# A change to a kernel

A Trainium2 kernel in Tile for eight cores. Each change is traced through the code before it is run; then its result is given, and at the end why.

## The inputs

From the reference program:

~~~python
kernel_name = 'mk_vit_tower_d1_tok_img1024_r4_d5178e'
~~~

The reference program's inputs, by name, type and shape, before any split over the cores:

~~~text
x: bfloat16 [4, 512, 256, 4]
L0_tok_weight: bfloat16 [256, 4]
L0_tok_weighted_sum: bfloat16 [256, 256]
L0_attn_qkv_w: bfloat16 [768, 256]
L0_attn_qkv_b: bfloat16 [768]
L0_attn_rpb: bfloat16 [16, 25]
L0_attn_proj_w: bfloat16 [256, 256]
L0_attn_proj_b: bfloat16 [256]
L0_ffn_controller: bfloat16 [256, 32, 4]
L0_ffn_f1: bfloat16 [256, 32, 4, 32]
L0_ffn_bias: bfloat16 [32, 4, 32]
L0_ffn_f2: bfloat16 [32, 4, 32, 256]
~~~

## The kernel

This version passes the check below.

~~~python
import numpy as np
import ml_dtypes
import concourse.bass as bass
from concourse import mybir
from concourse.libnrt import PhysicalAddress, get_dma_mask_from_physical, logical_to_physical_core_id
BF = mybir.dt.bfloat16
F32 = mybir.dt.float32
ACT = mybir.ActivationFunctionType
ALU = mybir.AluOpType
AX = mybir.AxisListType
NEG = -30000.0
def input_shard_spec():
    return {"x": (("core_a", "core_b"), None, None, None)}
def _f(ap, dims):
    return bass.AP(ap.tensor, ap.offset, [list(ap.ap[0])] + [list(d) for d in dims])
def _consts():
    bf = ml_dtypes.bfloat16
    p = np.arange(128)
    ident = np.eye(128, dtype=np.float32)
    flip = np.zeros((128, 128), np.float32)
    flip[p, (p // 32) * 32 + 31 - p % 32] = 1
    sumw = (p[:, None] // 32 == np.arange(64)[None, :] // 16).astype(np.float32)
    hm = ((p[:, None] // 16) % 4 == np.arange(128)[None, :] // 32).astype(np.float32)
    ca = np.concatenate([ident, flip, sumw, hm], axis=1).astype(bf)
    esel = np.zeros((128, 8, 128), np.float32)
    for s in range(8):
        for q in range(128):
            esel[16 * s + 4 * (q // 32) + q % 4, s, q] = 1
    gmask = ((p % 32) // 4)[:, None] == np.arange(256)[None, :] // 32
    tie = np.tile(np.linspace(0.0, 1e-6, 32).astype(np.float32), 8)
    hi = tie.astype(bf).astype(np.float32)
    tl = np.zeros((128, 128), np.float32)
    tr = np.zeros((128, 256), np.float32)
    tl[0:2] = 1
    tr[0] = hi
    tr[1] = tie - hi
    fbc = np.zeros((128, 128), np.float32)
    oneh = np.zeros((128, 32, 8, 4), np.float32)
    for t in range(32):
        oneh[t, t] = 1
    for e in range(4):
        fbc[32 + e] = np.where(p // 32 == e, 0.0, -1e30)
        oneh[32 + e, :, :, e] = 1
    cb = np.concatenate([esel.reshape(128, 1024), gmask, tl, tr, oneh.reshape(128, 1024)], axis=1).astype(bf)
    m = np.zeros((2, 128, 3, 44), np.float32)
    q = 31 - p % 32
    kk = np.arange(44)
    inter = (kk[None, :] >= q[:, None]) & (kk[None, :] <= q[:, None] + 12)
    k0 = kk - 6
    ni = np.maximum(q - 6, 0)
    start = (k0[None, :] >= ni[:, None]) & (k0[None, :] <= ni[:, None] + 12)
    k1 = 480 - 6 + kk
    ni = np.minimum(480 + q - 6, 512 - 13)
    end = (k1[None, :] >= ni[:, None]) & (k1[None, :] <= ni[:, None] + 12)
    for half in range(2):
        vs = [inter if half else start, inter, end if half else inter]
        for v in range(3):
            m[half, :, v] = np.where(vs[v], 0.0, NEG)
    return ca, cb, m.reshape(256, 132).astype(bf), fbc.astype(bf)
def kernel(tc, ins, outs):
    nc = tc.nc
    ins = {k: v[:] for k, v in ins.items()}
    out = outs[0][:]
    ca_np, cb_np, msk_np, fbc_np = _consts()
    ca_d = nc.inline_tensor(ca_np, name="ca_d")
    cb_d = nc.inline_tensor(cb_np, name="cb_d")
    msk_d = nc.inline_tensor(msk_np, name="msk_d")
    fbc_d = nc.inline_tensor(fbc_np, name="fbc_d")
    zero_d = nc.inline_tensor(np.zeros((1, 150), ml_dtypes.bfloat16), name="zero_d")
    pad_d = nc.dram_tensor("rpbpad", (1, 550), BF)
    with (
        tc.sbuf_pool(name="sb", bufs=1) as sb,
        tc.psum_pool(name="ph", bufs=1) as php,
        tc.psum_pool(name="ps", bufs=5) as psw,
    ):
        def T(shape, name, dt=BF, **k):
            return sb.tile(shape, dt, name=name, **k)
        def ps(shape, dt=F32):
            return psw.tile(shape, dt, name="w", tag="w")
        x2 = ins["x"].rearrange("b h i d -> (b h) (i d)")
        xo = [T([128, 1024], f"xo{t}") for t in range(2)]
        xh = T([32, 1024], "xh")
        ws = T([128, 2, 256], "ws")
        w4 = T([128, 2, 4], "w4")
        ca = T([128, 448], "ca")
        cb = T([128, 2688], "cb")
        msk = T([128, 132], "msk")
        qkvw = T([128, 6, 256], "qkvw")
        qkvb = T([128, 768], "qkvb")
        pjw = T([128, 2, 256], "pjw")
        pjb = T([128, 256], "pjb")
        ctl = T([128, 2, 128], "ctl")
        f1 = [T([128, 4096], f"f1_{t}") for t in range(2)]
        f2 = [T([128, 16, 256], f"f2_{t}") for t in range(2)]
        fbx = T([128, 128], "fbx")
        bias0 = T([128, 4, 44], "bias0")
        ones = T([128, 288], "ones")
        junk = T([128, 512], "junk")
        eps = T([128, 1], "eps", F32)
        ve = [T([128, 5, 4, 4, 16], f"ve{t}") for t in range(2)]
        pz = [[T([128, 8, 64], f"pz{t}{r}") for r in range(2)] for t in range(2)]
        every = [T([128, 7, 256], f"every{t}") for t in range(2)]
        wbank = php.tile([128, 512], F32, name="wbank")
        def warm(n, cols=512):
            for _ in range(n):
                nc.tensor.matmul(wbank[:, 0:cols], lhsT=junk[:, 0:128], rhs=junk[:, 0:cols], start=True, stop=True)
        with tc.manual_schedule(engines={mybir.EngineType.PE, mybir.EngineType.Activation, mybir.EngineType.DVE, mybir.EngineType.Pool, mybir.EngineType.SP}):
            nc.vector.memset(junk[:], 0.0)
            nc.scalar.preload_act_table_set("natural_log_exp_and_others")
            nc.sync.dma_start(out=ca[:], in_=ca_d[:, :])
            nc.scalar.dma_start(out=w4[:], in_=ins["L0_tok_weight"].rearrange("(t p) d -> p t d", p=128))
            nc.scalar.dma_start(out=ws[:], in_=ins["L0_tok_weighted_sum"].rearrange("(t p) i -> p t i", p=128))
            nc.gpsimd.dma_start(out=pad_d[:, 75:475], in_=ins["L0_attn_rpb"].rearrange("h k -> (h k)").rearrange("(o k) -> o k", o=1))
            nc.gpsimd.dma_start(out=_f(pad_d[:, 0:1], [[475, 2], [1, 75]]), in_=_f(zero_d[:, 0:1], [[75, 2], [1, 75]]))
            pid = nc.sync.partition_id()
            half = nc.sync.snap(pid % 2)
            for t in range(2):
                nc.sync.dma_start(out=xo[t][:], in_=x2[bass.ds(half * 256 + t * 128, 128), :])
            nc.scalar.dma_start(out=xh[:], in_=x2[240:272, :])
            nc.sync.dma_start(out=qkvw[:], in_=ins["L0_attn_qkv_w"].rearrange("(t p) c -> p t c", p=128))
            nc.sync.dma_start(out=msk[:], in_=msk_d[bass.ds(half * 128, 128), :])
            for hp in range(4):
                nc.sync.dma_start(out=bias0[32 * hp:32 * hp + 32, :, :],
                                  in_=bass.AP(pad_d[:, :].tensor, hp * 25 + 50, [[1, 32], [100, 4], [1, 44]]))
            nc.sync.dma_start(out=pjw[:], in_=ins["L0_attn_proj_w"].rearrange("(t p) c -> p t c", p=128))
            nc.sync.dma_start(out=ctl[:], in_=ins["L0_ffn_controller"].rearrange("(t p) e s -> p t (e s)", p=128))
            nc.sync.dma_start(out=cb[:], in_=cb_d[:, :])
            nc.sync.dma_start(out=fbx[32:128, :], in_=fbc_d[32:128, :])
            nc.sync.dma_start(out=fbx[0:32, :], in_=ins["L0_ffn_bias"].rearrange("e s f -> (e s f)").rearrange("(t q) -> t q", q=128))
            f1d = ins["L0_ffn_f1"].rearrange("(t p) e s f -> p t (e s f)", p=128)
            f2d = ins["L0_ffn_f2"].rearrange("e s f d -> (e s f) d").rearrange("(t p) d -> p t d", p=128)
            for t in range(2):
                nc.sync.dma_start(out=f1[t][:], in_=f1d[:, t, :])
            for t in range(2):
                nc.sync.dma_start(out=f2[t][:], in_=f2d[:, 16 * t:16 * t + 16, :])
            warm(7)
            nc.vector.memset(eps[:], 1e-5)
            nc.vector.memset(ones[:], 0.0)
            nc.vector.memset(qkvb[:], 0.0)
            nc.vector.memset(pjb[:], 0.0)
            nc.vector.memset(ones[0:1, :], 1.0)
            nc.gpsimd.dma_start(out=qkvb[0:1, :], in_=ins["L0_attn_qkv_b"].rearrange("(o c) -> o c", o=1))
            nc.gpsimd.dma_start(out=pjb[0:1, :], in_=ins["L0_attn_proj_b"].rearrange("(o c) -> o c", o=1))
            for t in range(2):
                for r in range(2):
                    nc.gpsimd.memset(pz[t][r][:], 0.0)
            for t in range(2):
                nc.gpsimd.memset(ve[t][:], 0.0)
            bt = T([128, 2, 3, 2, 44], "bt")
            for r in range(2):
                for hf in range(2):
                    nc.gpsimd.tensor_tensor(out=bt[:, r, :, hf, :], in0=_f(bias0[:, 2 * hf + r, :], [[0, 3], [1, 44]]),
                                            in1=msk[:].rearrange("p (v k) -> p v k", v=3), op=ALU.add)
            ident = ca[:, 0:128]
            flip = ca[:, 128:256]
            sumw = ca[:, 256:320]
            esel = cb[:, 0:1024]
            gmask = cb[:, 1024:1280]
            tl = cb[:, 1280:1408]
            tr = cb[:, 1408:1664]
            oneh = cb[:, 1664:2688]
            def act(o, i, func=ACT.Copy, **k):
                nc.scalar.activation(out=o, in_=i, func=func, **k)
            def acopy(o, i):
                nc.scalar.copy(out=o, in_=i)
            def vcopy(o, i):
                nc.vector.tensor_copy(out=o, in_=i)
            h = [php.tile([128, 512], F32, name=f"h{t}") for t in range(2)]
            ht = [h[t][:, 0:256] for t in range(2)]
            w4f = T([128, 2, 4], "w4f", F32)
            wt = [T([128, 4, 256], f"wt{ih}") for ih in range(2)]
            xt = [T([128, 8, 128], f"xt{t}") for t in range(2)]
            xth = T([128, 8, 32], "xth")
            hn = [T([128, 256], f"hn{t}") for t in range(2)]
            hnh = T([32, 256], "hnh")
            rs1t = T([128, 2], "rs1t", F32)
            qkvt = T([128, 2, 768], "qkvt")
            pjt = T([128, 2, 256], "pjt")
            hnt = T([128, 2, 256], "hnt")
            hnth = T([128, 2, 64], "hnth")
            kt = T([128, 2, 288], "kt")
            qe = [T([128, 2, 4, 4, 32], f"qe{t}") for t in range(2)]
            xn = [T([128, 256], f"xn{t}") for t in range(2)]
            xnt = [T([128, 2, 128], f"xnt{t}") for t in range(2)]
            pmT = [T([128, 128], f"pmT{t}") for t in range(2)]
            pm = [T([128, 128], f"pm{t}") for t in range(2)]
            dt_ = T([128, 8, 2, 128], "dt_")
            pe = [T([128, 8, 128], f"pe{t}") for t in range(2)]
            fo = [T([128, 256], f"fo{t}") for t in range(2)]
            it = [T([128, 8, 32], f"it{k}") for k in range(4)]
            inter = [T([128, 2, 256], f"inter{k}") for k in range(4)]
            def mm(o, l, r, start, stop, **k):
                nc.tensor.matmul(o, lhsT=l, rhs=r, start=start, stop=stop, skip_group_check=True, **k)
            def vmul(o, i, sc):
                nc.vector.tensor_scalar(out=o, in0=i, scalar1=sc, scalar2=None, op0=ALU.mult)
            def vrelu(o, i):
                nc.vector.tensor_scalar(out=o, in0=i, scalar1=0.0, scalar2=None, op0=ALU.max)
            def ln_stats(src, np_):
                st = sb.tile([np_, 6], F32, name="st", bufs=4)
                nc.vector.bn_stats(out=st[:], in_=src)
                return st
            def ln_aggr(st, np_):
                mvv = sb.tile([np_, 2], F32, name="mvv", bufs=4)
                nc.vector.bn_aggr(out=mvv[:], in_=st[:])
                return mvv
            def ln_rstd(mvv, np_):
                rs = sb.tile([np_, 2], F32, name="rs", bufs=4)
                act(rs[:, 0:1], mvv[:, 1:2], ACT.Ln, bias=eps[0:np_, :])
                act(rs[:, 1:2], rs[:, 0:1], ACT.Exp, scale=-0.5)
                return rs
            def ln_norm(dst, src, mvv, rs):
                nc.vector.tensor_scalar(out=dst, in0=src, scalar1=mvv[:, 0:1], scalar2=rs[:, 1:2], op0=ALU.subtract, op1=ALU.mult)
            def proj_bias(t):
                mm(ht[t], ones[:, 0:128], pjb[:], False, False)
            def chunk(src, c):
                ih, d = divmod(c, 4)
                return _f(src[:, 512 * ih + d:512 * ih + d + 1], [[4, 128]])
            def tok(dst, xt_):
                for c in range(8):
                    mm(dst, xt_[:, c, :], wt[c // 4][:, c % 4, :], c == 0, c == 7)
            def xtrans(t, cg):
                pt = ps([128, 4, 128], BF)
                for c in range(4):
                    nc.tensor.transpose(out=pt[:, c, :], in_=chunk(xo[t][:], 4 * cg + c), identity=ident)
                (acopy if t and not cg else vcopy)(xt[t][:, 4 * cg:4 * cg + 4, :], pt[:])
            vcopy(w4f[:], w4[:])
            dgs = [T([128, 4, 128], f"dg{oh}") for oh in range(2)]
            for oh in range(2):
                for d in range(4):
                    vmul(dgs[oh][:, d, :], ident, w4f[:, oh, d:d + 1])
            def wprod(oh, ih):
                pw = ps([128, 4, 128])
                mm(pw[:].rearrange("p a b -> p (a b)"), ws[:, oh, 128 * ih:128 * ih + 128], dgs[oh][:].rearrange("p a b -> p (a b)"), True, True)
                (vcopy if (oh, ih) == (0, 1) else acopy)(wt[ih][:, :, 128 * oh:128 * oh + 128], pw[:])
            for oh in range(2):
                for ih in range(2):
                    wprod(oh, ih)
            def hn_t(t):
                pt = ps([128, 2, 128], BF)
                for ch in range(2):
                    nc.tensor.transpose(out=pt[:, ch, :], in_=hn[t][:, 128 * ch:128 * ch + 128], identity=ident)
                (vcopy if t else acopy)(hnt[:, :, 128 * t:128 * t + 128], pt[:])
            qss = [T([128, 2, 128], f"qs{t}") for t in range(2)]
            def qproj(t):
                pq = ps([128, 2, 128])
                for hf in range(2):
                    for ch in range(2):
                        mm(pq[:, hf, :], qkvt[:, ch, 128 * hf:128 * hf + 128], hnt[:, ch, 128 * t:128 * t + 128], ch == 0, False)
                    mm(pq[:, hf, :], qkvb[:, 128 * hf:128 * hf + 128], ones[:, 0:128], False, True)
                act(qss[t][:], pq[:], scale=0.25)
            def qmask(t):
                nc.vector.tensor_tensor(out=qe[t][:].rearrange("p f b h q -> p (f b) h q"), in0=_f(qss[t][:, 0, 0:1], [[32, 8], [0, 4], [1, 32]]),
                                        in1=_f(ca[:, 320:321], [[0, 8], [32, 4], [1, 32]]), op=ALU.mult)
            xtrans(0, 0)
            xtrans(0, 1)
            pt = ps([128, 8, 32], BF)
            for c in range(8):
                nc.tensor.transpose(out=pt[:, c, :], in_=chunk(xh[:], c), identity=ident[0:32, 0:32])
            acopy(xth[:], pt[:])
            xtrans(1, 0)
            xtrans(1, 1)
            def qkvw_t(ch):
                pt = ps([128, 768], BF)
                for r in range(6):
                    nc.tensor.transpose(out=pt[:, 128 * r:128 * r + 128], in_=qkvw[:, r, 128 * ch:128 * ch + 128], identity=ident)
                return pt
            def score_bias(t):
                ss = [ps([128, 8, 44]) for r in range(2)]
                for r in range(2):
                    for n, (v, b0, nb) in enumerate([(0, 0, 1), (1, 1, 3)] if t == 0 else [(1, 0, 3), (2, 3, 1)]):
                        mm(ss[r][:, 2 * b0:2 * (b0 + nb), :], flip, _f(bt[:, r, v], [[0, nb], [44, 2], [1, 44]]), n == 0, False)
                    sm[t, r] = [ss[r], None]
            sm = {}
            tok(ht[0], xt[0])
            pq0 = qkvw_t(0)
            st0 = ln_stats(ht[0], 128)
            acopy(qkvt[:, 0, 0:256], pq0[:, 0:256])
            mv0 = ln_aggr(st0, 128)
            tok(ht[1], xt[1])
            rs0 = ln_rstd(mv0, 128)
            st1 = ln_stats(ht[1], 128)
            mv1 = ln_aggr(st1, 128)
            ln_norm(hn[0][:], ht[0], mv0, rs0)
            pq1 = qkvw_t(1)
            acopy(qkvt[:, 0, 256:512], pq0[:, 256:512])
            act(rs1t[:, 0:1], mv1[:, 1:2], ACT.Ln, bias=eps[:])
            acopy(qkvt[:, 1, 0:256], pq1[:, 0:256])
            act(rs1t[:, 1:2], rs1t[:, 0:1], ACT.Exp, scale=-0.5)
            acopy(qkvt[:, 0, 512:768], pq0[:, 512:768])
            vcopy(qkvt[:, 1, 256:512], pq1[:, 256:512])
            hh = ps([32, 256])
            tok(hh[:], xth)
            ln_norm(hn[1][:], ht[1], mv1, rs1t)
            sth = ln_stats(hh[:], 32)
            mvh = ln_aggr(sth, 32)
            hn_t(0)
            hn_t(1)
            rsh = ln_rstd(mvh, 32)
            acopy(qkvt[:, 1, 512:768], pq1[:, 512:768])
            qproj(0)
            ln_norm(hnh[:], hh[:], mvh, rsh)
            nc.gpsimd.tensor_copy(out=_f(hnth[:, 0, 16:17], [[64, 2], [16, 2], [1, 16]]), in_=_f(hnt[:, 0, 0:1], [[256, 2], [240, 2], [1, 16]]))
            def kproj(dst, src):
                n = dst.shape[-1]
                for hf in range(2):
                    for ch in range(2):
                        mm(dst[:, hf, :], qkvt[:, ch, 256 + 128 * hf:384 + 128 * hf], src(ch), ch == 0, False)
                    mm(dst[:, hf, :], qkvb[:, 256 + 128 * hf:384 + 128 * hf], ones[:, 0:n], False, True)
            def vproj(t):
                vproj_out(t, vproj_mm(t))
            def vproj_mm(t):
                j0, nj = (0, 4) if t == 0 else (4, 5)
                pv = ps([128, 5, 64])
                for j in range(nj):
                    for ch in range(2):
                        for hp in range(4):
                            jj = j0 + j
                            src = hnth[:, ch, 4 * jj:4 * jj + 32] if jj in (0, 8) else hnt[:, ch, 32 * jj - 16:32 * jj + 16]
                            mm(pv[32 * hp:32 * hp + 32, j, :], src,
                               _f(qkvt[:, ch, 512 + 16 * hp:513 + 16 * hp], [[64, 4], [1, 16]]), ch == 0, False, tile_position=(0, 32 * hp))
                    for hp in range(4):
                        mm(pv[32 * hp:32 * hp + 32, j, :], ones[:, 0:32], _f(qkvb[:, 512 + 16 * hp:513 + 16 * hp], [[64, 4], [1, 16]]),
                           False, True, tile_position=(0, 32 * hp))
                return pv
            def vproj_out(t, pv):
                nj = 4 + t
                vs = T([128, 5, 64], "vs", bufs=2)
                acopy(vs[:, 0:nj, :], pv[:, 0:nj, :])
                for hp in range(4):
                    nc.gpsimd.tensor_copy(out=ve[t][32 * hp:32 * hp + 32, 0:nj, :, hp, :],
                                          in_=vs[32 * hp:32 * hp + 32, 0:nj, :].rearrange("p j (c d) -> p j c d", d=16))
            def scores(t):
                for b in range(4):
                    for hf in range(2):
                        for r in range(2):
                            bg = 4 * t + b
                            mm(sm[t, r][0][:, 2 * b + hf, :], qe[t][64 * r:64 * r + 64, hf, b].rearrange("p a q -> p (a q)"),
                               kt[64 * r:64 * r + 64, hf, 32 * bg + 10:32 * bg + 54], False, b == 3 and hf == 1)
            def rowmax(t, r):
                mx = T([128, 8], "mx", BF, bufs=4)
                nc.vector.tensor_reduce(out=mx[:], in_=sm[t, r][0][:], axis=AX.X, op=ALU.max, negate=True)
                sm[t, r][1] = mx
            def subm(t, r):
                s, mx = sm[t, r]
                mm(s[:].rearrange("p a b -> p (a b)"), ident, _f(mx[:], [[1, 8], [0, 44]]), False, True)
            def probs(t, r):
                act(pz[t][r][:, :, 10:54], sm[t, r][0][:], ACT.Exp)
                pTr = T([128, 8, 2, 32], "pT", bufs=4)
                nc.vector.transpose(out=pTr[:].rearrange("p a b q -> p (a b q)"), in_=pz[t][r][:].rearrange("p a b -> p (a b)"))
                pT[t, r] = pTr
            def sums(t):
                psm = ps([128, 2, 128])
                for kb in range(2):
                    for r in range(2):
                        mm(psm[64 * r:64 * r + 64].rearrange("p f (b q) -> p f b q", q=32), sumw, _f(pT[t, r][:, 0, kb, :], [[64, 2], [128, 4], [1, 32]]), kb == 0, kb == 1)
                rl = T([128, 2, 128], "rl", F32, bufs=2)
                rc = T([128, 2, 128], "rc", F32, bufs=2)
                act(rl[:], psm[:], ACT.Ln)
                act(rc[:], rl[:], ACT.Exp, scale=-1.0)
                return rc
            def attend_mm(t, po, b):
                for hf in range(2):
                    for kb in range(2):
                        for r in range(2):
                            jj = 4 * t + b + kb
                            mm(po[64 * r:64 * r + 64, hf, 32 * b:32 * b + 32],
                               ve[jj >= 4][:, jj - 4 * (jj >= 4), 2 * hf + r].rearrange("p a d -> p (a d)"),
                               pT[t, r][:, 2 * b + hf, kb, :], kb == 0, kb == 1)
            def attend_out(t, po, rc):
                ot = T([128, 2, 128], "ot", bufs=2)
                nc.vector.tensor_tensor(out=ot[:], in0=po[:], in1=rc[:], op=ALU.mult)
                return ot
            def proj(t, ot):
                for hf in range(2):
                    mm(ht[t], ot[:, hf, :], pjt[:, hf, :], False, hf == 1)
            pk = ps([128, 2, 256])
            kproj(pk, lambda ch: hnt[:, ch, :])
            pt = ps([128, 2, 32], BF)
            for ch in range(2):
                nc.tensor.transpose(out=pt[:, ch, :], in_=hnh[:, 128 * ch:128 * ch + 128], identity=ident[0:32, 0:32])
            vcopy(_f(hnth[:, 0, 0:1], [[64, 2], [48, 2], [1, 16]]), pt[:].rearrange("p c (s k) -> p c s k", k=16))
            acopy(kt[:, :, 16:272], pk[:])
            qproj(1)
            qmask(0)
            pkh = ps([128, 2, 32])
            kproj(pkh, lambda ch: _f(hnth[:, ch, 0:1], [[48, 2], [1, 16]]))
            acopy(_f(kt[:, 0, 0:1], [[288, 2], [272, 2], [1, 16]]), pkh[:].rearrange("p c (s k) -> p c s k", k=16))
            score_bias(0)
            qmask(1)
            scores(0)
            vproj(0)
            proj_bias(0)
            proj_bias(1)
            score_bias(1)
            scores(1)
            for t, r in ((0, 0), (0, 1), (1, 0), (1, 1)):
                rowmax(t, r)
            subm(0, 0)
            pv1 = vproj_mm(1)
            pT = {}
            probs(0, 0)
            vproj_out(1, pv1)
            subm(0, 1)
            probs(0, 1)
            subm(1, 0)
            probs(1, 0)
            subm(1, 1)
            probs(1, 1)
            pt = ps([128, 2, 256], BF)
            for ch in range(2):
                for r in range(2):
                    nc.tensor.transpose(out=pt[:, ch, 128 * r:128 * r + 128], in_=pjw[:, r, 128 * ch:128 * ch + 128], identity=ident)
            acopy(pjt[:], pt[:])
            for t in range(2):
                nc.gpsimd.memset(every[t][:], 0.0)
            warm(4, 256)
            rc0 = sums(0)
            po0 = ps([128, 2, 128])
            for b in range(4):
                attend_mm(0, po0, b)
            ot0 = attend_out(0, po0, rc0)
            rc1 = sums(1)
            po1 = ps([128, 2, 128])
            attend_mm(1, po1, 0)
            proj(0, ot0)
            attend_mm(1, po1, 1)
            attend_mm(1, po1, 2)
            attend_mm(1, po1, 3)
            st0 = ln_stats(ht[0], 128)
            ot1 = attend_out(1, po1, rc1)
            mv0 = ln_aggr(st0, 128)
            rs0 = ln_rstd(mv0, 128)
            warm(3, 256)
            proj(1, ot1)
            warm(6, 256)
            st1 = ln_stats(ht[1], 128)
            mv1 = ln_aggr(st1, 128)
            rs1 = ln_rstd(mv1, 128)
            ln_norm(xn[0][:], ht[0], mv0, rs0)
            def xn_t(t):
                pt = ps([128, 2, 128], BF)
                for ch in range(2):
                    nc.tensor.transpose(out=pt[:, ch, :], in_=xn[t][:, 128 * ch:128 * ch + 128], identity=ident)
                (vcopy if t else acopy)(xnt[t][:], pt[:])
            def route_mm(t):
                pl = ps([128, 4, 32])
                plf = pl[:].rearrange("p g t -> p (g t)")
                mm(plf, tl, tr[:, 0:128], True, False)
                for ch in range(2):
                    mm(plf, ctl[:, ch, :], xnt[t][:, ch, :], False, ch == 1)
                return pl
            def route_out(t, pl):
                lm = T([128, 4], "lm", F32, bufs=2)
                nc.vector.tensor_reduce(out=lm[:], in_=pl[:], axis=AX.X, op=ALU.max)
                nc.vector.tensor_tensor(out=pmT[t][:].rearrange("p (g t) -> p g t", t=32), in0=pl[:], in1=_f(lm[:], [[1, 4], [0, 32]]), op=ALU.is_equal)
            def pm_t(t):
                pt = ps([128, 128], BF)
                nc.tensor.transpose(out=pt[:], in_=pmT[t][:], identity=ident)
                (vcopy if t else acopy)(pm[t][:], pt[:])
            def dispatch(t):
                for r in range(4):
                    pd = ps([128, 2, 128])
                    for d in range(2):
                        mm(pd[:, d, :], xn[t][32 * r:32 * r + 32, 128 * d:128 * d + 128], pm[t][32 * r:32 * r + 32, :], True, True, tile_position=(32 * r, 0))
                    (vcopy if t and r < 2 else acopy)(dt_[:, 4 * t + r], pd[:])
            def expand_mm(t, s2):
                pp = ps([128, 4, 128])
                for k in range(4):
                    s8 = 4 * s2 + k
                    mm(pp[:, k, :], esel[:, 128 * s8:128 * s8 + 128], pmT[t][:], k == 0, k == 3)
                return pp
            def expand_out(t, s2, pp):
                nc.vector.tensor_tensor(out=pe[t][:, 4 * s2:4 * s2 + 4, :], in0=pp[:], in1=_f(gmask[:, 128 * t:128 * t + 1], [[0, 4], [1, 128]]), op=ALU.mult)
            def expand(t, s2):
                expand_out(t, s2, expand_mm(t, s2))
            def inner(k):
                pi = ps([128, 8, 32])
                mm(pi[:].rearrange("p a b -> p (a b)"), fbx[:], oneh[:, 256 * k:256 * k + 256], True, False)
                for i in range(8):
                    ti = 8 * k + i
                    for d in range(2):
                        mm(pi[:, i, :], f1[d][:, 128 * ti:128 * ti + 128], _f(dt_[:, 0, d, 4 * ti:4 * ti + 1], [[256, 8], [1, 4]]), False, i == 7 and d == 1)
                act(it[k][:], pi[:], ACT.Relu)
            def outer(k):
                pi = ps([128, 2, 256])
                for k2 in range(2):
                    for c in range(4):
                        ti = 8 * k + 4 * k2 + c
                        mm(pi[32 * c:32 * c + 32, k2, :], it[k][:, 4 * k2 + c, :], f2[ti // 16][:, ti % 16, :], True, True, tile_position=(0, 32 * c))
                (vcopy if k % 2 else acopy)(inter[k][:], pi[:])
            def combine(t, k):
                for s8 in (2 * k, 2 * k + 1):
                    mm(ht[t], pe[t][:, s8, :], inter[k][:, s8 % 2, :], False, s8 == 7)
            xn_t(0)
            ln_norm(xn[1][:], ht[1], mv1, rs1)
            warm(3, 256)
            xn_t(1)
            pl0 = route_mm(0)
            route_out(0, pl0)
            pl1 = route_mm(1)
            warm(1, 256)
            pm_t(0)
            route_out(1, pl1)
            warm(1, 256)
            dispatch(0)
            pm_t(1)
            pp = expand_mm(0, 0)
            dispatch(1)
            expand_out(0, 0, pp)
            expand(0, 1)
            inner(0)
            expand(1, 0)
            inner(1)
            expand(1, 1)
            inner(2)
            inner(3)
            for k in range(4):
                outer(k)
            for k in range(4):
                combine(0, k)
            acopy(fo[0][:], ht[0])
            for k in range(4):
                combine(1, k)
            vcopy(fo[1][:], ht[1])
        with tc.collective(replica_groups=[list(range(8))], shared_outs=[every[0][:], every[1][:]], sems=2) as cc:
            for arm in tc.SwitchCoreId([mybir.EngineType.Pool]):
                rank = arm.logical % 8
                if rank:
                    dst = PhysicalAddress.from_phys(
                        logical_to_physical_core_id(arm.logical - rank, arm.node_id_4), node_id=arm.node_id_4)
                    for t in range(2):
                        cc.remote_dma(every[t][:, rank - 1, :], fo[t][:], remote_sem=cc.sems[t], pid=dst.pnc, routing_id=dst.rid,
                                      dma_engine_mask=get_dma_mask_from_physical(arm.pa.phys, dst.phys))
                else:
                    base = arm.logical
                    cc.wait_entry_barrier(synchronizes=[every[0][:], every[1][:]])
                    for t in range(2):
                        n = 0
                        for r in range(1, 8):
                            src = logical_to_physical_core_id(base + r, arm.node_id_4)
                            n += bin(get_dma_mask_from_physical(src, arm.pa.phys)).count("1")
                        cc.wait_inc(cc.sems[t], n, acquire=[every[t][:]])
        of = out.rearrange("b h d -> (b h) d").rearrange("(r t p) d -> p t r d", p=128, t=2)
        with tc.manual_schedule(engines={mybir.EngineType.SP}):
            for t in range(2):
                nc.sync.dma_start(out=of[:, t, 0], in_=fo[t][:])
            nc.sync.dma_start(out=of[:, 0, 1:8], in_=every[0][:])
        nc.scalar.dma_start(out=of[:, 1, 1:8], in_=every[1][:])
~~~

## The check

Each version is built for the chip and then run in the instruction-level simulator with its race detector on. The run must end, and the outputs must be finite and agree with the reference within bounds. A version can fail by a data race, a semaphore race, a deadlock, NaN or inf, wrong values, a read of memory that it has not written, or a refusal by the build. The simulator fills memory that was never written with NaN and refuses most reads of bytes that still belong to an earlier tile. Tile gives a tile its slot at its first write; tiles of one tag take their slots in the order in which the code first writes them, while other ready work may be reordered; a deadlock over slots is found when the kernel is built.

## Change 1, to the kernel above

~~~diff
--- before.py
+++ after.py
@@ -173,7 +173,6 @@
             xth = T([128, 8, 32], "xth")
             hn = [T([128, 256], f"hn{t}") for t in range(2)]
             hnh = T([32, 256], "hnh")
-            rs1t = T([128, 2], "rs1t", F32)
             qkvt = T([128, 2, 768], "qkvt")
             pjt = T([128, 2, 256], "pjt")
             hnt = T([128, 2, 256], "hnt")
@@ -239,7 +238,7 @@
                 pt = ps([128, 2, 128], BF)
                 for ch in range(2):
                     nc.tensor.transpose(out=pt[:, ch, :], in_=hn[t][:, 128 * ch:128 * ch + 128], identity=ident)
-                (vcopy if t else acopy)(hnt[:, :, 128 * t:128 * t + 128], pt[:])
+                acopy(hnt[:, :, 128 * t:128 * t + 128], pt[:])
             qss = [T([128, 2, 128], f"qs{t}") for t in range(2)]
             def qproj(t):
                 pq = ps([128, 2, 128])
@@ -281,31 +280,31 @@
             st1 = ln_stats(ht[1], 128)
             mv1 = ln_aggr(st1, 128)
             ln_norm(hn[0][:], ht[0], mv0, rs0)
-            pq1 = qkvw_t(1)
-            acopy(qkvt[:, 0, 256:512], pq0[:, 256:512])
-            act(rs1t[:, 0:1], mv1[:, 1:2], ACT.Ln, bias=eps[:])
-            acopy(qkvt[:, 1, 0:256], pq1[:, 0:256])
-            act(rs1t[:, 1:2], rs1t[:, 0:1], ACT.Exp, scale=-0.5)
-            acopy(qkvt[:, 0, 512:768], pq0[:, 512:768])
-            vcopy(qkvt[:, 1, 256:512], pq1[:, 256:512])
+            acopy(qkvt[:, 0, 256:768], pq0[:, 256:768])
             hh = ps([32, 256])
             tok(hh[:], xth)
-            ln_norm(hn[1][:], ht[1], mv1, rs1t)
+            rs1 = ln_rstd(mv1, 128)
             sth = ln_stats(hh[:], 32)
             mvh = ln_aggr(sth, 32)
             hn_t(0)
+            pq1 = qkvw_t(1)
+            ln_norm(hn[1][:], ht[1], mv1, rs1)
+            score_bias(0)
+            rsh = ln_rstd(mvh, 32)
+            vcopy(qkvt[:, 1, 0:256], pq1[:, 0:256])
+            acopy(qkvt[:, 1, 256:512], pq1[:, 256:512])
             hn_t(1)
-            rsh = ln_rstd(mvh, 32)
+            ln_norm(hnh[:], hh[:], mvh, rsh)
             acopy(qkvt[:, 1, 512:768], pq1[:, 512:768])
             qproj(0)
-            ln_norm(hnh[:], hh[:], mvh, rsh)
+            proj_bias(0)
+            proj_bias(1)
             nc.gpsimd.tensor_copy(out=_f(hnth[:, 0, 16:17], [[64, 2], [16, 2], [1, 16]]), in_=_f(hnt[:, 0, 0:1], [[256, 2], [240, 2], [1, 16]]))
-            def kproj(dst, src):
+            def kproj(dst, hf, src):
                 n = dst.shape[-1]
-                for hf in range(2):
-                    for ch in range(2):
-                        mm(dst[:, hf, :], qkvt[:, ch, 256 + 128 * hf:384 + 128 * hf], src(ch), ch == 0, False)
-                    mm(dst[:, hf, :], qkvb[:, 256 + 128 * hf:384 + 128 * hf], ones[:, 0:n], False, True)
+                for ch in range(2):
+                    mm(dst, qkvt[:, ch, 256 + 128 * hf:384 + 128 * hf], src(ch), ch == 0, False)
+                mm(dst, qkvb[:, 256 + 128 * hf:384 + 128 * hf], ones[:, 0:n], False, True)
             def vproj(t):
                 vproj_out(t, vproj_mm(t))
             def vproj_mm(t):
@@ -373,24 +372,23 @@
             def proj(t, ot):
                 for hf in range(2):
                     mm(ht[t], ot[:, hf, :], pjt[:, hf, :], False, hf == 1)
-            pk = ps([128, 2, 256])
-            kproj(pk, lambda ch: hnt[:, ch, :])
             pt = ps([128, 2, 32], BF)
             for ch in range(2):
                 nc.tensor.transpose(out=pt[:, ch, :], in_=hnh[:, 128 * ch:128 * ch + 128], identity=ident[0:32, 0:32])
             vcopy(_f(hnth[:, 0, 0:1], [[64, 2], [48, 2], [1, 16]]), pt[:].rearrange("p c (s k) -> p c s k", k=16))
-            acopy(kt[:, :, 16:272], pk[:])
             qproj(1)
             qmask(0)
             pkh = ps([128, 2, 32])
-            kproj(pkh, lambda ch: _f(hnth[:, ch, 0:1], [[48, 2], [1, 16]]))
+            for hf in range(2):
+                kproj(pkh[:, hf, :], hf, lambda ch: _f(hnth[:, ch, 0:1], [[48, 2], [1, 16]]))
             acopy(_f(kt[:, 0, 0:1], [[288, 2], [272, 2], [1, 16]]), pkh[:].rearrange("p c (s k) -> p c s k", k=16))
-            score_bias(0)
+            for hf in range(2):
+                pk = ps([128, 256])
+                kproj(pk[:], hf, lambda ch: hnt[:, ch, :])
+                acopy(kt[:, hf, 16:272], pk[:])
             qmask(1)
+            vproj(0)
             scores(0)
-            vproj(0)
-            proj_bias(0)
-            proj_bias(1)
             score_bias(1)
             scores(1)
             for t, r in ((0, 0), (0, 1), (1, 0), (1, 1)):
@@ -399,9 +397,9 @@
             pv1 = vproj_mm(1)
             pT = {}
             probs(0, 0)
-            vproj_out(1, pv1)
             subm(0, 1)
             probs(0, 1)
+            vproj_out(1, pv1)
             subm(1, 0)
             probs(1, 0)
             subm(1, 1)
@@ -413,7 +411,7 @@
             acopy(pjt[:], pt[:])
             for t in range(2):
                 nc.gpsimd.memset(every[t][:], 0.0)
-            warm(4, 256)
+            warm(1, 256)
             rc0 = sums(0)
             po0 = ps([128, 2, 128])
             for b in range(4):
@@ -422,8 +420,8 @@
             rc1 = sums(1)
             po1 = ps([128, 2, 128])
             attend_mm(1, po1, 0)
+            attend_mm(1, po1, 1)
             proj(0, ot0)
-            attend_mm(1, po1, 1)
             attend_mm(1, po1, 2)
             attend_mm(1, po1, 3)
             st0 = ln_stats(ht[0], 128)
@@ -458,11 +456,12 @@
                 nc.tensor.transpose(out=pt[:], in_=pmT[t][:], identity=ident)
                 (vcopy if t else acopy)(pm[t][:], pt[:])
             def dispatch(t):
-                for r in range(4):
-                    pd = ps([128, 2, 128])
+                for r2 in range(2):
+                    pd = ps([128, 2, 2, 128])
                     for d in range(2):
-                        mm(pd[:, d, :], xn[t][32 * r:32 * r + 32, 128 * d:128 * d + 128], pm[t][32 * r:32 * r + 32, :], True, True, tile_position=(32 * r, 0))
-                    (vcopy if t and r < 2 else acopy)(dt_[:, 4 * t + r], pd[:])
+                        for r in (2 * r2, 2 * r2 + 1):
+                            mm(pd[:, r % 2, d, :], xn[t][32 * r:32 * r + 32, 128 * d:128 * d + 128], pm[t][32 * r:32 * r + 32, :], True, True, tile_position=(32 * r, 0))
+                    (vcopy if t and r2 == 0 else acopy)(dt_[:, 4 * t + 2 * r2:4 * t + 2 * r2 + 2], pd[:])
             def expand_mm(t, s2):
                 pp = ps([128, 4, 128])
                 for k in range(4):
@@ -496,17 +495,19 @@
             warm(3, 256)
             xn_t(1)
             pl0 = route_mm(0)
+            warm(1, 256)
             route_out(0, pl0)
             pl1 = route_mm(1)
-            warm(1, 256)
+            warm(2, 256)
             pm_t(0)
             route_out(1, pl1)
+            warm(2, 256)
+            dispatch(0)
             warm(1, 256)
-            dispatch(0)
             pm_t(1)
-            pp = expand_mm(0, 0)
+            warm(2, 256)
             dispatch(1)
-            expand_out(0, 0, pp)
+            expand(0, 0)
             expand(0, 1)
             inner(0)
             expand(1, 0)
~~~

### Trace

1. Hunks in order.
 - `rs1t` is dropped.
 - `hn_t` always copies on ScalarE.
 - The stage after `tok(ht[1], ...)` is reordered: one `acopy` of `pq0[:, 256:768]`, `ln_rstd(mv1)` from tag `rs`, `qkvw_t(1)` later, `score_bias(0)` and `proj_bias` earlier.
 - `kproj` takes one `hf`. `pkh` comes before `pk`, and `pk` becomes two [128, 256] tiles of tag `w`.
 - `vproj(0)` moves before `scores(0)`.
 - `vproj_out(1, pv1)` moves after `probs(0, 1)`.
 - Warm counts change.
 - `attend_mm(1, po1, 1)` moves before `proj(0, ot0)`.
 - `dispatch` puts two values of `r` in one `pd` of [128, 2, 2, 128].
 - `expand(0, 0)` moves after `dispatch(1)`.

2. Does every name exist before it is used? `score_bias` and `sm = {}` stand before `tok(ht[0], xt[0])`, so the early `score_bias(0)` finds both. `bt`, `flip`, `ones` and `pjb` are written earlier. `rs1` is assigned by `rs1 = ln_rstd(mv1, 128)` before `ln_norm(hn[1][:], ht[1], mv1, rs1)`. No other use of `rs1t` remains. `pT = {}` still precedes `probs(0, 0)`.

3. Tag `rs` has `bufs=4` and now five tiles: rs0, rs1, rsh, then the second rs0 and rs1. The fifth takes a slot whose last reader is a `ln_norm` of the first stage, long before it. `st` and `mvv` keep their counts. This closes.

4. Is `qkvt` fully written? Row 0 is covered by 0:256 and 256:768. Row 1 is covered by `vcopy` 0:256, `acopy` 256:512 and `acopy` 512:768, all from `pq1`. `qproj(0)` needs columns 0:256 of both rows, written before it in program order, and Tile adds the waits. Full coverage.

5. Can the five slots of tag `w` lock? Live tiles are followed in first-write order.
 - `pq0`, `hh`, pt of `hn_t(0)`, `pq1` and `ss[0]` make five. `ss[1]` needs one back. `pq0` is released by `acopy(qkvt[:, 0, 256:768], ...)`, which does not depend on `score_bias`.
 - pt of `hn_t(1)` takes the slot of `hn_t(0)`, whose `acopy` waits only on its own transposes.
 - `hh` ends at `ln_norm(hnh[:], ...)`. On VectorE this stands after `ln_norm(hn[1])` and the `vcopy`, neither of which waits on `hn_t(1)`.
 - From here two slots stay with `sm[0, r]`. The qproj(0) tile, pt of hnh, the qproj(1) tile, `pkh`, two `pk` tiles and the vproj(0) tile pass through the other three, each freed by one copy or activation.
 - `score_bias(1)` makes four held, and `pv1` is the fifth. `probs(0, 0)` and `probs(0, 1)` need no new `w` tile, so ScalarE reaches the copy of `pv1` behind them. `subm` writes in place. The pt for `pjw` follows releases.
 No cycle appears.

6. Does the early `score_bias(0)` keep its bias until `scores(0)`? For t = 0, r = 0 the first matmul writes columns of blocks 0:2 with start, then blocks 2:8 without start. The Trainium skill's PSUM page says a start clears the bits of the whole bank on the written quadrants and that a later matmul without start overwrites where the bit is clear. So the second part is an overwrite, and scores then add. No other tile shares the bank while `sm[0, r]` lives. The bias survives.

7. `proj_bias(0)` and `proj_bias(1)` now follow `qproj(0)`. They add to `ht[t]` with start False. The reads of the unbiased `ht` are `ln_norm(hn[0][:], ...)` and `ln_norm(hn[1][:], ...)`, both written earlier in the code, so a write-after-read dependency holds them apart. The bits are set by `tok`, so they accumulate. The values stay right.

8. `kproj(pkh[:, hf, :], hf, ...)`: dst is [128, 32] with n = 32. For `pk[:]` n = 256, and kt columns 16:272 hold 256. With hf = 1, `pkh` clears the bits of the finished hf = 0 group but not its data, and nothing more is added to hf = 0. `hnth` columns 0:16 and 48:64 are written by the `vcopy` before, and 16:48 by GpSimd, which `vproj(0)` reads under a Tile dependency.

9. `vproj_out(1, pv1)` after `probs(0, 1)`: `ve[1]` is read only in `attend_mm`, later. `proj(0, ot0)` between different `attend_mm` calls writes `h0`, not `po1`. Warm matmuls write only `wbank`. These moves are harmless.

10. `dispatch` shapes: `pd` is 2·2·128·4 = 2048 bytes, exactly one bank. `dt_[:, 4 * t + 2 * r2:4 * t + 2 * r2 + 2]` is [128, 2, 2, 128], the shape of `pd[:]`. For t = 0, r2 = 0: d = 0 writes pd[:, 0, 0] from r = 0 and pd[:, 1, 0] from r = 1, then d = 1 the same. For t = 1, r2 = 1, r = 2, 3 land in dt_ 6 and 7. All groups are single matmuls with start, so a clear loses nothing. Indices and values agree with the earlier loop.

11. Are those matmuls ordered against each other? The operands start at partition 32·r and carry `tile_position=(32 * r, 0)` with K = 32 and M = 128. At t = 0, r2 = 0 the issue order is row tile 0, row tile 32, row tile 0, row tile 32, all writing partitions 0..127 of one bank. The old loop gave each r its own `pd`, so one bank saw one row tile, and both d of an r shared its rows. The Trainium skill's tensor page says matmuls in distinct row groups run concurrently, starting about 4 ns apart. Its PSUM page says different row tiles may not access one bank at the same time, that the ISA does not restrict it, and that two such writes into one bank × quadrant raise the collision at 4 or more fp32 columns. Each matmul here has 128 columns.

12. Could a wait separate the pair? Both are TensorE instructions writing disjoint columns of one tile. Tile gives two TensorE instructions queue order only, which suffices except across row tiles. No semaphore, `warm` or copy lies between r = 2·r2 and r = 2·r2 + 1 in the inner loop; the copy comes after all four. The r = 0 and r = 1 writes can overlap in the bank. The same holds for all four `pd` tiles.

13. Does the kernel have another such case that would make this harmless? `scores` uses 64-row tiles but writes `sm[t, r]`, one bank per r. `vproj_mm`, `sums`, `attend_mm` and `outer` are column tiles over disjoint partitions, which the skill allows in one bank. So `dispatch` is the only place with two row tiles of one tiling mode in one bank.

14. `expand(0, 0)` after `dispatch(1)` reads `pmT[0]` and takes one slot that its own VectorE multiply frees. It is clean.

15. Weighing: allocation, coverage and accumulation close. The one fault is in `dispatch`, where adjacent matmuls of different row tiles write one PSUM bank with nothing ordering them, on every schedule. The forecast is a PSUM bank conflict reported by the race check; the remaining doubt is whether the check models row tiles.

Verdict before the run: it fails with a data race (chance of passing: 13 in 100).

### Result

The version failed with a data race.

~~~text
concourse.bass_interp.WorkerRaceCondition: Worker process crashed during simulation: 1 (exit code 1), 2 (exit code 1), 3 (exit code 1), 4 (exit code 1), 5 (exit code 1), 6 (exit code 1), 7 (exit code 1), 8 (exit code 1)
Worker 1 raised bass_rust.PsumBankConflict: PSUM bank conflict (core 0): PE WRITE(w_754) and the earlier PE WRITE(w_754) both use PSUM bank 4, partitions 0-31, and nothing orders them: the earlier instruction is PE instruction #730 and engine PE is only synchronized with PE instructions through #724. PSUM collision: two Tensor Engine matmuls from different row tiles (stationary operands at SBUF partitions 0 and 32, tiling mode 32x128) write the same PSUM bank quadrant (partitions 0-127 and 0-127) without ordering. The PE array runs different row tiles of one tiling mode concurrently; on trn2 t [cut]
Prior Instruction I-755 :  PE Matmult wait:S[Activation_88]>=39 out=[dt.float32@w_754_set:[[512, 128], [1, 128]]] in=[dt.bfloat16@pm0_212_set:[[128, 32], [1, 128]], dt.bfloat16@xn0_206_set:[[256, 32], [1, 128]]] start_tensor_calc=True stop_tensor_calc=True tile_size=(32, 128) tile_position=(0, 0) ldweights=False  layer=timed_kernel
Current Instruction I-756 :  PE Matmult out=[dt.float32@w_754_set+256:[[512, 128], [1, 128]]] in=[dt.bfloat16@pm0_212_set+4096:[[128, 32], [1, 128]], dt.bfloat16@xn0_206_set+8192:[[256, 32], [1, 128]]] start_tensor_calc=True stop_tensor_calc=True tile_size=(32, 128) tile_position=(32, 0) ldweights=False  layer=timed_kernel
Prior Instruction Traceback:
File "kernel.py", line 505, in kernel
dispatch(0)
File "kernel.py", line 463, in dispatch
mm(pd[:, r % 2, d, :], xn[t][32 * r:32 * r + 32, 128 * d:128 * d + 128], pm[t][32 * r:32 * r + 32, :], True, True, tile_position=(32 * r, 0))
File "kernel.py", line 192, in mm
nc.tensor.matmul(o, lhsT=l,
~~~

## Trying a fix

Step 11 found this fault: in `dispatch(0)`, I-755 at tile position (0, 0) and I-756 at (32, 0) write `w_754` in PSUM bank 4 with nothing ordering them. A repair must give each row tile its own `pd`; ordering inside a shared bank would need waits that queue order cannot supply.

~~~diff
--- before.py
+++ after.py
@@ -457,10 +457,9 @@
                 (vcopy if t else acopy)(pm[t][:], pt[:])
             def dispatch(t):
-                for r2 in range(2):
-                    pd = ps([128, 2, 2, 128])
+                for r in range(4):
+                    pd = ps([128, 2, 128])
                     for d in range(2):
-                        for r in (2 * r2, 2 * r2 + 1):
-                            mm(pd[:, r % 2, d, :], xn[t][32 * r:32 * r + 32, 128 * d:128 * d + 128], pm[t][32 * r:32 * r + 32, :], True, True, tile_position=(32 * r, 0))
-                    (vcopy if t and r2 == 0 else acopy)(dt_[:, 4 * t + 2 * r2:4 * t + 2 * r2 + 2], pd[:])
+                        mm(pd[:, d, :], xn[t][32 * r:32 * r + 32, 128 * d:128 * d + 128], pm[t][32 * r:32 * r + 32, :], True, True, tile_position=(32 * r, 0))
+                    (vcopy if t and r < 2 else acopy)(dt_[:, 4 * t + r], pd[:])
             def expand_mm(t, s2):
                 pp = ps([128, 4, 128])
~~~

Each `pd` again receives one row tile, and a slot is reused only after its copy, so writes of different row tiles never meet unordered in a bank. The two dispatches now take eight tiles of tag `w` instead of four, but each is freed by one copy that needs no later tile. The other reordered stages stay; stages after `dispatch(0)` have not been reached, so a hidden fault there is the remaining risk, and a small one. Chance of passing: 90 in 100.

The patched version passed the check.

The run confirms that one row tile per `pd` passes, with the change's other hunks kept; the patched version was not run on a chip. The patch cures the fault. It gives up the paired evacuation: eight copies instead of four. "A repair must give each row tile its own `pd`" is too strong: ordering inside one bank is a second way, as the same sentence grants. No other place needs mending.

## Why change 1 failed

The rule comes from the message and the Trainium skill's PSUM page: different row tiles may not access one bank at the same time, and software has to order them. Before the change, a `pd` per `r` protected these lines, since two live tiles never share a bank.

A chip would be harmed (not run): the skill reports error 1004 for such writes at four or more fp32 columns per matmul, and these have 128.

The trace in hindsight. The forecast was right, and steps 11 and 12 decided it. Recounted, 2048 bytes for `pd`, 128 columns per matmul and five tiles of tag `rs` hold. Step 13 stands for row tiles of one tiling mode: `scores`, with 64-row operands, gives each r its own tile, and the tiled matmuls it lists besides are column tiles over disjoint partitions. Step 7's list of the reads of the unbiased `ht` is short: `ln_stats(ht[0], 128)` and `ln_stats(ht[1], 128)` read it too, but they also stand before `proj_bias`, so its finding holds. The result settles step 15's doubt whether the check models row tiles. Step 5's slot finding fits, since the program was built, and the patched version keeps the other hunks of the change.

To carry over. When matmuls of different row tiles of one tiling mode are packed into one PSUM tile, check whether two row tiles then write the same bank and quadrant with nothing ordering them; disjoint columns do not separate them.
